# A change to a kernel

A Trainium2 kernel in raw Bass for eight cores. Each change is traced through the code before it is run; then its result is given, and at the end why.

## The inputs

The reference program's inputs, by name, type and shape, before any split over the cores:

~~~text
L0_attn_x: float32 [8, 4096, 1024]
L0_attn_bv_q: float32 [16, 64]
L0_attn_bv_k: float32 [16, 64]
L0_attn_bv_v: float32 [16, 64]
L0_ffn_w_gate: int32 [3072, 1024]
L0_ffn_w_up: int32 [3072, 1024]
L0_ffn_w_down: int32 [1024, 3072]
L1_attn_W_qkv: float32 [1024, 3072]
L1_attn_b_qkv: float32 [3072]
L1_attn_ln_w: float32 [1024]
L1_attn_ln_b: float32 [1024]
L1_ffn_packed_weight: int32 [262144]
L1_ffn_weight_scale: float32 [1]
L1_ffn_bias: float32 [1024]
~~~

## The kernel

This version passes the check below. Parts that the changes do not touch are left out, as marked.

~~~python
import numpy as np
import concourse.bass as bass
import concourse.mybir as mybir
import concourse.bass_utils as bass_utils
from contextlib import ExitStack
F32 = mybir.dt.float32
BF16 = mybir.dt.bfloat16
I32 = mybir.dt.int32
AF = mybir.ActivationFunctionType
ALU = mybir.AluOpType
AX = mybir.AxisListType
T = 4096
D = 1024
NB = 8
NH = 24
EPS = 1e-5
NF = 3
BANKS = 7
LOADS = 60
L_WD, L_QK, L_V, L_WT = 24, 48, 52, 56
# ... lines 21 to 26 stand in the diff
WRING = 5
JOBS = 8
SW = (128, 256, 384, 384, 256, 128)
# ... lines 30 to 33 left out
def attention_visits(b):
    n = 4 * b + 4
    first = 8 * sum(4 * i + 4 for i in range(b))
    out = []
    width = lambda p: 1 - p / 4 if p < 4 else 1
    due = {}
# ... lines 40 to 43 left out
    def sums(group):
        items = [("av", b, first + 4 * j + k) for j in group for k in range(4)]
        if (group[-1] + 1) % (b + 1) == 0:
            items.append(("oe", b, group[-1] // (b + 1)))
        return items, 0.2 + 0.9 * len(group)
    for r in range(4 * n):
        c, p = divmod(2 * r, n)
        items, time = [], 0.0
        if r in due:
            items, time = sums(due[r])
        behind = 6 if b else 4
# ... lines 55 to 68 stand in the diff
            for _, scored, items in attention_visits(b) for item in items]
def norm_items(stage, b):
    a, f, t = "a" + stage, "b" + stage, "t" + stage
# ... lines 72 to 74 left out
def dense_items(b):
    out = []
    for h in range(NH):
# ... lines 78 to 86 left out
    for kind, i in (("a2", 2), ("a2", 3), ("b2", 2), ("b2", 3), ("t2", 2), ("t2", 3)):
        out.append((1.4, (kind, b, i)))
    out += [(1.8, ("q", b, o)) for o in range(8)]
    out.append((1.8, ("r", b, 0)))
# ... lines 91 to 94 left out
def last_items():
    b = LAST
    half = lambda g: ([("q", b, 8 * g + o) for o in range(8)] + [("r", b, g)])
# ... lines 98 to 104 stand in the diff
    norm = lambda i: [("a2", b, i), ("a2", b, i + 1), ("b2", b, i), ("b2", b, i + 1)]
    t2 = lambda i: [("t2", b, i), ("t2", b, i + 1)]
# ... lines 107 to 125 stand in the diff
def prep_items(b):
    out = [("xl", b, i) for i in range(4)] if b != 1 else []
    for kind, i in (("pa", 0), ("pa", 1), ("pb", 0), ("pa", 2), ("pb", 1), ("pt", 0), ("pa", 3),
                    ("pb", 2), ("pt", 1), ("pb", 3), ("pt", 2), ("pt", 3)):
        out.append((kind, b, i))
    return out + [("ks", b, 0)]
def merged(*streams):
    return [item for _, item in merged_at(*streams)]
def merged_at(*streams):
    out = []
    for s, (lo, hi, items) in enumerate(streams):
        total, done = sum(cost for cost, _ in items) or 1.0, 0.0
        for n, (cost, item) in enumerate(items):
# ... lines 139 to 141 left out
def tensor_time(kind, b, i):
    if kind in ("a1", "b1", "t1") or kind in ("a2", "b2", "t2") and i > 1:
        return 1.0
    if kind == "s":
        return 9 * (BANDS if b < LAST else HALVES)[i][2] / 2300
    if kind in ("q", "r") and b == LAST:
        return 0.9
    if kind == "ot":
        return 0.5
    return {"pt": 0.5, "t1": 0.5, "t2": 0.5, "t3": 0.5, "pr": 1.8, "pc": 4.0, "g": 1.8, "u": 1.8,
            "y": 1.8, "q": 1.8, "r": 1.8, "v": 1.8, "o": 0.65, "z": 1.8}.get(kind, 0.0)
def placed(rest, visits):
    total = sum(tensor_time(*item) for item in rest)
    after = list(zip(visits, visits[1:]))
    gaps = lambda pace: [max(0.0, pace * one[1] - two[0]) for one, two in after]
    low, high = 0.0, 1000.0
    for _ in range(60):
# ... lines 159 to 172 stand in the diff
    seq = prep_items(0)[:4] + [("fa", 0, 0)] + prep_items(0)[4:]
    seq += [("w0", 0, 0), ("rc", 0, 0)] + [("wx", 0, n) for n in range(6)]
    seq += merged((0.0, 1.0, attention_items(0)), (0.9, 1.7, product), (1.001, 1.5, norm_items("1", 0)),
                  (1.3, 1.75, spread(prep_items(1))))
    streams = [(1.03, 1.35, spread([("wx", 0, n) for n in range(6, 12)])),
               (1.12, 1.28, spread([("tu", 0, i) for i in range(2)])),
# ... lines 179 to 197 stand in the diff
        return [LOADS * b + i]
    if b == LAST and kind == "q" and i > 7:
        return [LOADS * NB + (i - 8) // 2]
    if b == LAST and kind in ("v", "z") and i % 4:
        first = LOADS * NB + (4 if i % 4 == 1 else 8) + 8 * (kind == "z") + 2 * (i // 4)
        return [first, first + 1]
    if kind == "q":
        return [LOADS * b + L_QK + i // 2]
    if kind == "y":
        return [LOADS * b + L_WD + i]
    if kind in ("v", "z"):
        first = {"v": L_V + 2 * (i // 4), "z": L_WT + 2 * (i // 4)}[kind]
        return [LOADS * b + first, LOADS * b + first + 1]
    return []
class Use:
    def __init__(self, bank, turn):
        self.bank, self.turn, self.number = bank, turn, None
class Load:
    def __init__(self, which):
        self.which, self.slot, self.before, self.turn, self.last = which, None, None, 0, None
# ... lines 218 to 225 left out
        last = 1 + n % 2 if n < L_WD else 0
# ... lines 227 to 229 left out
class Plan:
    def __init__(self):
# ... lines 232 to 239 left out
        self.use, self.job, self.load = {}, {}, {}
        place = {item: n for n, item in enumerate(base)}
        left, turns, held, n = [-1] * BANKS, [0] * BANKS, [], 0
        scored = max(place[item] for item in base if item[0] == "qk")
        self.slice = {}
        def take(item):
            banks = BANKS if item[1] == LAST and place[item[0:3]] > scored + 8 else NF
            bank = min((k for k in range(banks) if k not in held), key=lambda k: left[k])
            self.use[item] = Use(bank, turns[bank])
            left[bank], turns[bank] = place[item[0:3]], turns[bank] + 1
# ... lines 250 to 260 stand in the diff
                if i % 6 == 5:
                    for k in (0, 1):
                        self.use["y", b, i - 5, k].number = n + k
                        left[held[k]] = place[item]
                    held, n = [], n + 1
                self.slice[item] = n
                n += 1
            if item[0] in NORMS:
                self.job[item] = len(self.job)
            for one in loads_of(*item):
                self.load.setdefault(one, Load(one)).last = item
        free = [None] * WRING
        turns = {}
        for one in self.load.values():
            one.slot = min(range(WRING), key=lambda s: -1 if free[s] is None else place[free[s].last])
            one.before, free[one.slot] = free[one.slot], one
            turns[one.slot, one.converts] = one.turn = turns.get((one.slot, one.converts), 0) + 1
# ... lines 278 to 288 stand in the diff
            kind = {"pa": "pb", "ap": "bp"}.get(kind, "b" + kind[1])
            assert place[kind, b, i] < place[jobs[n]]
        self.converted = {one.tile: one for one in self.load.values() if one.stores}
        todo = list(self.load.values())
        self.seq = []
        chunk, summed, stored, at = CHUNKS, -1, -1, -1
        for item in base:
            if item[0] == "w0":
                while todo[0].before is None:
# ... lines 298 to 315 left out
class Prog:
    def __init__(self, nc, es):
# ... lines 318 to 334 left out
        sb = lambda name, shape, dt: es.enter_context(nc.sbuf_tensor(name, shape, dt))
        self.con = {n: sb("c_" + n, [128, w], F32) for n, w in cols.items()}
        self.idf = sb("idf", [128, 128], F32)
        self.idb = sb("idb", [128, 128], BF16)
        self.tri2 = sb("tri2", [128, 2, 128], BF16)
        self.band = sb("band", [128, 384], BF16)
        self.half = sb("half", [128, 1], F32)
        self.b2 = [sb(f"b2{n}", [128, 8, 2], BF16) for n in "qk"]
        self.cq = sb("cq", [128, 8], F32)
# ... lines 344 to 351 stand in the diff
        assert CHUNKS == 8
        self.qh = [sb(f"qh{i}", [128, 512], BF16) for i in range(2)]
        self.at = [sb(f"at{i}", [128, 2, 512], BF16) for i in range(ATS)]
        self.aout = (self.x[2].bitcast(BF16).ap().rearrange("p i d -> p (i d)")
                     .rearrange("p (t n j) -> p t n j", t=8, n=8))
        self.of = [sb(f"of{i}", [128, 512], F32) for i in range(2)]
        self.xnt = [sb(f"xnt{i}", [128, D], BF16) for i in range(2)]
        self.xq = [sb(f"xq{i}", [128, D], BF16) for i in range(2)]
        self.fm = sb("fm", [128, 8, 512], BF16)
        self.fq = sb("fq", [128, 8, 512], BF16)
        self.sg = [sb(f"sg{i}", [128, 512], F32) for i in range(2)]
# ... lines 363 to 368 stand in the diff
        self.hk = self.h[:, 8192:12288].rearrange("p (c k) -> p c k", c=8)
        self.pki = self.fm.bitcast(I32).ap().rearrange("p c k -> p (c k)")
        self.tmp = self.xq[0].bitcast(I32)
        kl = self.kl.ap().rearrange("p c k -> p (c k)")
        self.unpacked = [kl[:, 0:2048], kl[:, 2048:4096]]
        self.vl = sb("vl", [128, 6, D], BF16)
        self.w = [sb(f"w{i}", [128, 2048], BF16) for i in range(WRING)]
        vl = self.vl.ap().rearrange("p t d -> p (t d)")
        klf = self.kl.ap().rearrange("p c k -> p (c k)")
# ... lines 378 to 386 left out
        self.cs = [sb(f"cs{i}", [128, 1], F32) for i in range(2)]
        self.inv = [sb(f"inv{i}", [128, 1], F32) for i in range(4)]
        ps = lambda name, shape, dt: es.enter_context(nc.psum_tensor(name, shape, dt))
        self.S = [ps(f"S{i}", [128, 2, 512], F32) for i in range(2)]
        self.O = ps("O", [128, 512], F32)
        self.F = [ps(f"F{i}", [128, 512], F32) for i in range(NF)]
        self.Fb = [f.bitcast(BF16)[:] for f in self.F]
        for S in self.S:
# ... lines 395 to 397 left out
        sem = lambda n: es.enter_context(nc.semaphore(n))
        self.ld, self.io, self.msk, self.sgn, self.scl = map(sem, "ld io msk sgn scl".split())
        self.ldr = sem("ldr")
        self.al, self.b2d, self.pcd, self.pce = map(sem, "al b2d pcd pce".split())
        self.ast = sem("ast")
        self.tun, self.tst = sem("tun"), [sem(f"tst{i}") for i in range(2)]
        self.xl = [sem(f"xl{i}") for i in range(4)]
        self.cl = [sem(f"cl{i}") for i in range(CHUNKS)]
        self.wl = [sem(f"wl{i}") for i in range(WRING)]
        self.wc = [sem(f"wc{i}") for i in range(WRING)]
# ... lines 408 to 414 stand in the diff
        self.qs, self.qk, self.sa, self.mk, self.av, self.oe = map(sem, "qs qk sa mk av oe".split())
        self.ls, self.lv, self.la, self.lp, self.vb, self.xb = map(sem, "ls lv la lp vb xb".split())
        self.kvt = sem("kvt")
        self.qb = sem("qb")
        self.sd, self.pl, self.zs, self.xd, self.ch, self.cn, self.pb = map(sem, "sd pl zs xd ch cn pb".split())
# ... lines 420 to 430 stand in the diff
        if b == LAST:
            return self.fq[:].rearrange("p c k -> p (c k)")[:, s0:s0 + n]
        return self.h[:, 6656 + s0:6656 + s0 + n]
    def centred(self, n):
# ... lines 435 to 441 stand in the diff
        e.wait_ge(sem, value)
def wait_free(e, G, u):
    wait(e, G.fr[u.bank], u.turn)
def wait_freed(e, G, item):
    u = G.plan.use[item]
    e.wait_ge(G.fr[u.bank], u.turn + 1)
def wait_filled(e, G, item):
    number = G.plan.slice[item] if item[0] == "y" else G.plan.use[item].number
    e.wait_ge(G.pf, number + 1)
def wait_weights(e, G, load):
    one = G.plan.load[load]
    e.wait_ge((G.wc if one.converts else G.wl)[one.slot], 16 * one.turn)
def wait_slot(e, G, one):
    if one.before is not None:
        wait_filled(e, G, one.before.last)
        if one.before.stores:
            e.wait_ge(G.wst[one.slot], 16 * one.before.stored)
def sync_program(G, e):
    P = G.plan
    back, names = set(), list(G.cin)
    for kind, b, i in P.seq:
        if kind == "xl":
            wait(e, G.ost, 64 * (b - 2))
# ... lines 465 to 476 left out
        elif kind == "ks" and b > 1:
            for n in range(4):
                wait_freed(e, G, ("pt", b, n))
            e.dma_start(out=G.kvd[:, b, :, 0:512].rearrange("c p k -> p c k"),
                        in_=G.keys(b)).then_inc(G.kvs, 16)
# ... lines 482 to 498 left out
        elif kind == "wl" and not P.load[i].converts:
# ... lines 500 to 512 left out
            elif one.n < L_WT:
                first = P.converted[one.tile]
                e.wait_ge(G.wst[first.slot], 16 * first.stored)
# ... lines 516 to 521 left out
        for load in loads_of(kind, b, i):
            one = P.load[load]
            if one.stores and load not in back:
                wait_weights(e, G, load)
                e.dma_start(out=G.wb[one.tile], in_=G.w[one.slot][:]).then_inc(G.wst[one.slot], 16)
                back.add(load)
    e.wait_ge(G.ost, 64 * NB)
def gpsimd_program(G, e):
    P = G.plan
    def rstd(item):
        J = P.job[item]
# ... lines 533 to 542 left out
    e.memset(G.half[:], -0.5).then_inc(G.io, 1)
    e.wait_ge(G.io, 2)
    for item in P.seq:
        kind, b, i = item
        if kind in NORMS:
# ... lines 548 to 554 left out
        elif kind == "b3":
            e.wait_ge(*((G.ch, 6 * (4 * b + i) + 1) if b < LAST else (G.cn, i + 1)))
            e.tensor_tensor(out=G.x[b % 3][:, i, :], in0=G.x[b % 3][:, i, :], in1=G.con["bias"][:],
                            op=ALU.add).then_inc(G.pb, 1)
# ... lines 559 to 569 left out
        elif kind == "ks" and b < 2:
            e.wait_ge(G.vb, 4 * b + 4)
            e.dma_start(out=G.kvd[:, b, :, 512:1024].rearrange("c p d -> p c d"),
                        in_=G.values(b).rearrange("p c i d -> p c (i d)")).then_inc(G.vst0, 16)
# ... lines 574 to 580 stand in the diff
            for name in list(G.cin)[G.ncols:]:
                e.dma_start(out=G.con[name][:], in_=G.cin[name][:]).then_inc(G.ldr, 16)
            e.dma_start(out=G.pki, in_=G.pk[:]).then_inc(G.ldr, 16)
def scalar_program(G, a):
    P = G.plan
    def attend(b, g):
        _, c, p = P.step[g]
        n = 512 - 128 * p if p < 4 else 512
        a.wait_ge(G.qk, g + 1)
        wait(a, G.av, g - ATS + 1)
        a.activation(out=G.at[g % ATS][:, :, 0:n], in_=G.S[g % 2][:, :, 0:n], func=AF.Sigmoid,
                     scale=0.5).then_inc(G.sa, 1)
# ... lines 593 to 596 left out
    for item in P.seq:
        kind, b, i = item
# ... lines 599 to 601 left out
        if kind == "b3" and b == LAST:
            J = P.job["a3", b, i]
            a.wait_ge(G.lv, J + 1)
            a.activation(out=G.centred(4 * b + i)[0], in_=G.x[b % 3][:, i, :], func=AF.Identity,
                         bias=G.mv[J % JOBS][:, 0:1], scale=-1.0).then_inc(G.cn, 1)
            continue
        if kind not in ("pr", "g", "q", "r", "o") and (kind != "t3" or b < LAST):
            continue
        u = P.use[item]
        F, freed = G.F[u.bank], G.fr[u.bank]
        a.wait_ge(G.pf, u.number + 1)
# ... lines 613 to 616 left out
        elif kind == "g":
            if i > 1 or b:
                wait_freed(a, G, ("u", b if i > 1 else b - 1, (i - 2) % NH))
            a.activation(out=G.sg[i % 2][:], in_=F[:], func=AF.Sigmoid,
                         scale=1.0 / 127.0).then_inc(G.sd, 1)
        elif kind == "q":
            if b == 0 and i == 0:
                a.wait_ge(G.pcd, 5)
            o, lo, n = (i, 0, 512) if b < LAST else (i % 8, i // 8 * 256, 256)
            if b == LAST and i == 0:
                wait_filled(a, G, ("y", b, 11))
            if b == LAST and i == 8:
                wait_filled(a, G, ("y", b, 23))
            a.activation(out=G.h[:, o * 512 + lo:o * 512 + lo + n], in_=F[:, 0:n], func=AF.Identity,
                         bias=G.cq[:, o:o + 1], scale=1.0 / 512.0).then_inc(freed, 1)
        elif kind == "t3":
            a.activation(out=G.fm[:, :, i * 128:(i + 1) * 128],
                         in_=G.Fb[u.bank][:, 0:1024].rearrange("p (c k) -> p c k", c=8), func=AF.Copy
# ... lines 635 to 646 stand in the diff
                         ).then_inc(freed, 1)
def tensor_program(G, t):
    P = G.plan
    def scores(b, g):
        _, c, p = P.step[g]
        if b and p % 4 == 0:
            t.wait_ge(G.cl[g // 4 % CHUNKS], 16 * (g // 4 // CHUNKS))
        if p == 0:
            t.wait_ge(G.qs, 8 * b + c + 1)
        wait(t, G.sa, g - 1)
        q0 = 128 * p if p < 4 else 0
        keys, Q = G.kv[g // 4 % CHUNKS] if b else G.fq[:, c, :], G.qh[c % 2]
        for h in (0, 1):
            r = slice(64 * h, 64 * h + 64)
            mm = t.matmul(G.S[g % 2][:, h, 0:512 - q0], keys[r, p % 4 * 128:p % 4 * 128 + 128],
                          Q[r, q0:512], start=True, stop=True)
        mm.then_inc(G.qk, 1)
    def sums(b, g):
        _, c, p = P.step[g]
        m = 8 * b + c
        t.wait_ge(G.sa, g + 1)
        if p < 4:
            t.wait_ge(G.mk, 4 * m + p + 1)
        if p == 0:
            wait(t, G.oe, m)
        q0 = 128 * p if p < 4 else 0
        values = G.kv[g // 4 % CHUNKS][:, 512 + p % 4 * 128:640 + p % 4 * 128] if b else (
            G.vst[:, c, p, :])
        for h in (0, 1):
            mm = t.matmul(G.O[64 * h:64 * h + 64, q0:512], values[:, 64 * h:64 * h + 64],
                          G.at[g % ATS][:, h, 0:512 - q0], start=p == 0, stop=p == 4 * b + 3,
                          tile_position=(0, 64 * h))
        mm.then_inc(G.av, 1)
    def turn_bf16(part, u):
        for c in range(8):
            mm = t.transpose(G.Fb[u.bank][:, c * 128:(c + 1) * 128], part(c), G.idb[:])
        mm.then_inc(G.pf, 1)
    def turn_f32(src, u):
        for i in range(4):
            mm = t.transpose(G.F[u.bank][:, i * 128:(i + 1) * 128], src[:, i * 128:(i + 1) * 128],
                             G.idf[:])
# ... lines 688 to 710 stand in the diff
            for j in range(4):
                h0 = (n % 6 * 4 + j) * 512 + i * 128
                mm = t.matmul(G.F[u.bank][:], G.h[:, h0:h0 + 128],
                              weights(load)[:, j * 512:j * 512 + 512],
                              start=n % 6 == 0 and j == 0, stop=n % 6 == 5 and j == 3)
            if k or n % 6 == 5:
                mm.then_inc(G.pf, 1)
    def turned(b, dc):
        k0 = 4 * b % 6 * 128
# ... lines 720 to 722 left out
    def product(n, u):
        it, jh = divmod(n, 2)
        for oc in range(8):
            wq, wk = G.wq_at[it // 2], G.wk_at[oc // 2]
            w0, k0 = (it % 2 * 8 + oc) * 128, oc % 2 * 1024 + jh * 512
            mm = t.matmul(G.F[u.bank][:], wq[:, w0:w0 + 128], wk[:, k0:k0 + 512], start=oc == 0,
                          stop=oc == 7)
        mm.then_inc(G.pf, 1)
    def bias_products(u):
        bq, bk = G.b2
        F = G.F[u.bank]
        for n in range(8):
            for oc in range(8):
                k0 = oc % 2 * 1024 + n * 128
                t.matmul(F[:, 2 * n:2 * n + 2], G.wk_at[oc // 2][:, k0:k0 + 128], bq[:, oc, :],
                         start=oc == 0, stop=oc == 7)
            for oc in range(8):
                w0 = (n % 2 * 8 + oc) * 128
                t.matmul(F[:, 16 + 2 * n:18 + 2 * n], G.wq_at[n // 2][:, w0:w0 + 128], bk[:, oc, :],
                         start=oc == 0, stop=oc == 7)
        for n in range(16):
# ... lines 744 to 756 stand in the diff
                mm = t.matmul(G.F[u.bank][0:1, lo:hi], G.wtk[:, dc:dc + 1], keys, start=dc == 0 and lo == 0,
                              stop=dc == 7 and hi == (512 if half is None else 256))
        mm.then_inc(G.pf, 1)
    def band_scores(b, i, u):
        j, q0, width = (BANDS if b < LAST else HALVES)[i]
        k0 = (4 * b - 2 + j) % 6 * 128
        for dc in range(8):
            mm = t.matmul(G.F[u.bank][:, 0:width], G.kl[:, dc, k0:k0 + 128],
                          G.h[:, dc * 512 + q0:dc * 512 + q0 + width], start=dc == 0, stop=False)
        mm = t.matmul(G.F[u.bank][:, 0:width], G.ones[:], G.srow[:, q0:q0 + width], start=False,
                      stop=True)
        mm.then_inc(G.pf, 1)
    def band_sums(b, i, half, u):
        tiles = G.banded(b, i)
        for n, (j, s0) in enumerate(tiles):
            mm = t.matmul(G.F[u.bank][:], G.masked(b, s0, 128),
# ... lines 773 to 792 stand in the diff
            turn_bf16(lambda c: G.values(b)[:, c, i, :], u)
        elif kind in ("t1", "t2"):
            k = 8 * b + 4 * (kind == "t2") + i
# ... lines 796 to 798 left out
        elif kind == "t3":
            t.wait_ge(G.qb, 4 * b + i + 1)
            wait_free(t, G, u)
            turn_bf16(lambda c: G.xq[i % 2][:, c * 128:(c + 1) * 128], u)
        elif kind == "ot":
            t.wait_ge(G.oe, 8 * b + i + 1)
# ... lines 805 to 816 stand in the diff
            wait_free(t, G, u)
            product(i, u)
# ... lines 819 to 821 left out
            bias_products(u)
        elif kind == "r":
# ... lines 824 to 839 stand in the diff
            wait_freed(t, G, ("r", b, half))
            wait_free(t, G, u)
            band_scores(b, i, u)
        elif kind == "o":
            if b < LAST:
# ... lines 845 to 847 left out
                wait_freed(t, G, ("v", b, 4 + i // 2))
                wait_freed(t, G, ("s", b, (2, 3, 6, 7)[i // 2]))
# ... lines 850 to 859 stand in the diff
    def statistics(item, row):
        J = P.job[item]
# ... lines 862 to 869 left out
    def normalise(item, out, row, done):
        J = P.job[item]
# ... lines 872 to 878 stand in the diff
        z, zi = G.centred(n)
        v.wait_ge(G.lp, J + 1)
        c0 = 6 * n if b < LAST else 24 * LAST + 5 * i - 1
        if b < LAST:
            v.tensor_scalar(out=z, in0=G.x[b % 3][:, i, :], scalar1=mean, scalar2=None,
                            op0=ALU.subtract).then_inc(G.ch, 1)
            v.wait_ge(G.ch, c0 + 1)
        else:
            v.wait_ge(G.cn, i + 1)
        v.reduce_max(out=mx[:], in_=z, axis=AX.X, apply_absolute_value=True).then_inc(G.ch, 1)
        v.wait_ge(G.ch, c0 + 2)
        v.tensor_scalar(out=am[:], in0=mx[:], scalar1=rs, scalar2=1e-5, op0=ALU.mult,
                        op1=ALU.max).then_inc(G.ch, 1)
        v.wait_ge(G.ch, c0 + 3)
        v.reciprocal(out=ri[:], in_=am[:]).then_inc(G.ch, 1)
        v.tensor_scalar(out=G.inv[n % 4][:], in0=am[:], scalar1=con["wsc"][:], scalar2=1.0 / 127.0,
                        op0=ALU.mult, op1=ALU.mult)
# ... lines 896 to 901 stand in the diff
        v.wait_ge(G.ch, c0 + 6)
        if n > 1:
            wait_filled(v, G, ("t3", (n - 2) // 4, (n - 2) % 4))
        v.tensor_scalar(out=G.xq[n % 2][:], in0=zi, scalar1=127.0, scalar2=None,
                        op0=ALU.min).then_inc(G.qb, 1)
    def wait_filled_tile(k):
        if k > 1:
            v.wait_ge(G.pf, P.t_use(k - 2) + 1)
    def unpack(n):
        half, g = divmod(n, 2)
        out = G.unpacked[n % 2].rearrange("p (c s r) -> p c s r", c=4, s=2)
        wait(v, G.tst[n % 2], 16 * (n // 2))
        if n == 0:
            G.values_stored(v, 1)
        for k in range(4):
            s, c = divmod(k, 2)
            pk = G.pki[:, 1024 * g + 512 * c:1024 * g + 512 * c + 512]
            wait(v, G.tun, 8 * n + 2 * k)
# ... lines 920 to 926 left out
    for out, val, op in ((G.idf[:], 0.0, ALU.is_equal), (G.idb[:], 0.0, ALU.is_equal),
                         (G.tri2[:, 0, :], 0.0, ALU.is_ge), (G.tri2[:, 1, :], 0.0, ALU.is_ge)):
        v.tensor_scalar(out=out, in0=G.iot[:, 0:128], scalar1=val, scalar2=None,
                        op0=op).then_inc(G.msk, 1)
    v.tensor_scalar(out=G.band[:, 0:256], in0=G.iot[:, 0:256], scalar1=0.0, scalar2=None,
# ... lines 932 to 939 stand in the diff
        if kind == "pa":
            v.wait_ge(*((G.x1l[i], 16) if b == 1 else (G.xl[i], 16 * max(b, 1))))
# ... lines 942 to 951 left out
        elif kind == "qs":
# ... lines 953 to 966 left out
            elif i == 0:
                for n in range(4):
                    wait_freed(v, G, ("pt", 0, n))
            if 8 * b + i > 1:
                v.wait_ge(G.qk, P.unit_end[8 * b + i - 2] + 1)
            v.tensor_scalar(out=G.qh[i % 2][:], in0=G.kv[g // 4 % CHUNKS][:, 0:512] if b else G.fq[:, i, :],
                            scalar1=con["bvq"][:, i:i + 1], scalar2=None,
                            op0=ALU.mult).then_inc(G.qs, 1)
        elif kind == "qk":
            if P.step[i][2] < 4:
                at = G.at[i % ATS][:, :, 0:128]
                v.wait_ge(G.sa, i + 1)
                v.tensor_tensor(out=at, in0=at, in1=G.tri2[:], op=ALU.mult).then_inc(G.mk, 1)
        elif kind == "oe":
            m = 8 * b + i
            v.wait_ge(G.av, P.unit_end[m] + 1)
            if m > 1:
                wait_filled(v, G, ("ot", (m - 2) // 8, (m - 2) % 8))
            v.tensor_scalar(out=G.of[i % 2][:], in0=G.O[:], scalar1=con["bvv"][:, i:i + 1],
                            scalar2=None, op0=ALU.mult).then_inc(G.oe, 1)
        elif kind == "a1":
            wait_freed(v, G, ("ot", b, 7))
# ... lines 989 to 992 left out
        elif kind in ("b1", "b2"):
# ... lines 994 to 1000 left out
        elif kind == "bp":
            n, J = 4 * b + i, P.job["ap", b, i]
            z = G.centred(n)[0]
# ... lines 1004 to 1009 left out
                                   op0=ALU.mult, op1=ALU.add).then_inc(G.xd, 1)
        elif kind == "a3":
# ... lines 1012 to 1018 stand in the diff
                part = x[:, 2 * (i // 12) + k, i // 6 % 2 * 512:i // 6 % 2 * 512 + 512]
                v.wait_ge(G.pf, u.number + 1)
                v.scalar_tensor_tensor(out=part, in0=G.F[u.bank][:], scalar=1.0 / 127.0, in1=part,
                                       op0=ALU.mult, op1=ALU.add).then_inc(G.fr[u.bank], 1)
        if kind not in USES_BANK or kind in ("pr", "q", "r", "o") or kind == "t3" and b == LAST:
            continue
        u = P.use[item]
# ... lines 1026 to 1034 stand in the diff
            fm, k0 = G.fq if kind == "t1" else G.fm, i * 128
            if kind == "t2":
                fm, k0 = G.kl, (4 * b + i) % 6 * 128
# ... lines 1038 to 1045 stand in the diff
            one = lambda n: F[:, n:n + 16].rearrange("p (c k) -> p c k", k=2)
            v.tensor_copy(out=G.cq[:], in_=one(0)[:, :, 0]).then_inc(G.pcd, 1)
            v.tensor_copy(out=G.wtf[:], in_=one(16)[:, :, 0]).then_inc(G.pcd, 1)
            v.tensor_copy(out=G.bb[:], in_=F[0:1, 32:34]).then_inc(G.pcd, 1)
# ... lines 1050 to 1052 left out
            v.scalar_tensor_tensor(out=G.bb[:, 1:2], in0=G.bb[:, 0:1], scalar=1.0, in1=G.bb[:, 1:2],
# ... lines 1054 to 1061 left out
        elif kind == "ot":
            part = x[:, :, i * 128:(i + 1) * 128]
            v.tensor_tensor(out=part, in0=part, in1=F[:].rearrange("p (i d) -> p i d", i=4),
                            op=ALU.add).then_inc(freed, 1)
        elif kind == "g":
            v.wait_ge(G.sd, NH * b + i + 1)
# ... lines 1068 to 1075 left out
        elif kind == "v":
            half = i // 4
# ... lines 1078 to 1080 left out
        elif kind == "s":
# ... lines 1082 to 1084 left out
            v.tensor_tensor(out=G.masked(b, SO[j] + beyond, width), in0=F[:, 0:width],
                            in1=G.band[:, m0:m0 + width], op=ALU.mult).then_inc(freed, 1)
        elif kind == "z":
            n, half = 4 * b + i % 4, i // 4
            part = x[:, i % 4, half * 512:half * 512 + 512]
            v.wait_ge(G.pb, n + 1)
            v.scalar_tensor_tensor(out=part, in0=F[:], scalar=G.inv[n % 4][:], in1=part,
                                   op0=ALU.mult, op1=ALU.add).then_inc(freed, 1)
# ... lines 1093 to 1099 stand in the diff
                block.sync(lambda e: sync_program(G, e))
                block.gpsimd(lambda e: gpsimd_program(G, e))
                block.scalar(lambda a: scalar_program(G, a))
                block.tensor(lambda t: tensor_program(G, t))
                block.vector(lambda v: vector_program(G, v))
        _NC.append(nc)
    return _NC[0]
def _stage_consts(inputs):
    f32 = np.float32
    g = lambda k: np.asarray(inputs[k])
    rows = lambda a: np.ascontiguousarray(np.broadcast_to(a.astype(f32).reshape(1, -1), (128, a.size)))
# ... lines 1111 to 1143 left out
~~~

## The check

Each version is built for the chip and then run in the instruction-level simulator with its race detector on. The run must end, and the outputs must be finite and agree with the reference within bounds. A version can fail by a data race, a semaphore race, a deadlock, NaN or inf, wrong values, a read of memory that it has not written, or a refusal by the build. The simulator fills memory that was never written with NaN and refuses most reads of bytes that still belong to an earlier tile.

## Change 1, to the kernel above

~~~diff
--- before.py
+++ after.py
@@ -21,6 +21,7 @@
 TILES = 44
 LAST = NB - 1
 LEAD = 0.06
+AHEAD = (0.06,)*8
 CHUNKS = 8
 ATS = 6
 GROUP = 1
@@ -55,14 +56,17 @@
         if 2 * r > behind and (2 * r - behind) % n == 0:
             items.append(("ot", b, (2 * r - behind) // n - 1))
             time += 0.5
-        if r == 0:
+        if r == 0 and b < 2:
             items.append(("qs", b, 0))
-        if p == n - 2 and c < 7:
-            items.append(("qs", b, c + 1))
+        if p == n - 2 and (c < 7 or 0 < b < LAST):
+            items.append(("qs", b, c + 1) if c < 7 else ("qs", b + 1, 0))
         g = first + 2 * r
         both = width(p) + width(p + 1)
-        out.append((time + 0.1 + 0.23 * both, both, items + [("qk", b, g), ("qk", b, g + 1)]))
-    last = sums(due[4 * n + 1])[0] + [("ot", b, 7)]
+        items += [("qk", b, g), ("qk", b, g + 1)]
+        if r == 0 and b > 1:
+            items.append(("ot", b - 1, 7))
+        out.append((time + 0.1 + 0.23 * both, 0.4 + 0.8 * both, items))
+    last = sums(due[4 * n + 1])[0] + ([("ot", b, 7)] if b in (0, LAST) else [])
     return out + [(0.0, 0.0, [("ot", b, 6)] + last if n == 4 else last)]
 def attention_items(b):
     return [(scored / 2, item) if item[0] == "qk" else (0.0, item)
@@ -98,7 +102,7 @@
     v = lambda i: [("v", b, i), ("v", b, 4 + i)]
     values = lambda g: [("v", b, 4 * h + 2 * g + k) for h in (0, 1) for k in (0, 1)]
     sums = lambda i: [("o", b, 2 * i), ("o", b, 2 * i + 1), ("ap", b, i)]
-    chain = lambda i: [("bp", b, i), ("a3", b, i), ("b3", b, i)]
+    chain = lambda i: [("bp", b, i), ("a3", b, i), ("b3", b, i), ("c3", b, i)]
     turn = lambda i: [("t3", b, i)]
     rows = lambda i: [("z", b, i), ("z", b, 4 + i), ("st", b, i)]
     y = lambda lo, hi: [("y", b, n) for n in range(lo, hi)]
@@ -107,19 +111,27 @@
     s = lambda *js: [("s", b, j) for j in js]
     return (y(0, 13) + norm(0) + y(13, 16) + t2(0) + half(0) + s(0, 1, 2) + v(0) + sums(0)
             + y(16, 20) + chain(0) + y(20, 24) + norm(2) + v(1) + s(3) + sums(1) + turn(0) + rows(0) + t2(2) + half(1) + chain(1)
-            + s(4, 5, 6) + v(2) + sums(2) + turn(1) + s(7) + v(3) + sums(3) + [("bp", b, 2)] + rows(1) + [("a3", b, 2), ("bp", b, 3), ("b3", b, 2), ("a3", b, 3)]
-            + turn(2) + [("b3", b, 3)] + rows(2) + turn(3) + rows(3))
+            + s(4, 5, 6) + v(2) + sums(2) + turn(1) + s(7) + v(3) + sums(3) + [("bp", b, 2)] + rows(1) + [("a3", b, 2), ("bp", b, 3), ("b3", b, 2), ("c3", b, 2), ("a3", b, 3)]
+            + turn(2) + [("b3", b, 3), ("c3", b, 3)] + rows(2) + turn(3) + rows(3))
 def late_items(b):
     out = []
-    for s in range(7):
+    for s in range(8):
+        if s < 4:
+            out += [(1.0, ("o", b, 2 * s)), (1.0, ("o", b, 2 * s + 1))]
         if 2 <= s < 6:
-            out.append((2.0, ("b3", b, s - 2)))
+            out.append((1.5, ("b3", b, s - 2)))
+        if 3 <= s < 7:
+            out.append((1.0, ("t3", b, s - 3)))
+        if 1 <= s < 5:
+            out.append((1.5, ("bp", b, s - 1)))
+        if 2 <= s < 6:
+            out.append((1.0, ("c3", b, s - 2)))
+        if 1 <= s < 5:
+            out.append((1.5, ("a3", b, s - 1)))
         if s < 4:
-            out += [(1.0, ("o", b, 2 * s)), (1.0, ("o", b, 2 * s + 1)), (1.0, ("ap", b, s))]
-        if 1 <= s < 5:
-            out += [(1.5, ("bp", b, s - 1)), (1.5, ("a3", b, s - 1))]
-        if s >= 3:
-            out += [(1.0, ("t3", b, s - 3)), (1.0, ("z", b, s - 3))]
+            out.append((1.0, ("ap", b, s)))
+        if 3 <= s < 7:
+            out.append((1.0, ("z", b, s - 3)))
     for i in range(4):
         out += [(1.0, ("z", b, 4 + i)), (0.0, ("st", b, i))]
     return out
@@ -159,14 +171,23 @@
         pace = (low + high) / 2
         low, high = (pace, high) if sum(gaps(pace)) < total else (low, pace)
     out, due, time = [], 0.0, 0.0
-    rest = list(rest)
+    rest = [(item, tensor_time(*item)) for item in rest]
     for (_, _, items), gap in zip(visits, gaps(pace) + [0.0]):
-        while rest and time + tensor_time(*rest[0]) / 2 < due:
-            time += tensor_time(*rest[0])
-            out.append(rest.pop(0))
+        while rest:
+            item, cost = rest[0]
+            whole = item[0] not in SPLIT or cost < tensor_time(*item)
+            if time + cost * (0.5 if whole else 0.75) < due:
+                time += cost
+                out.append(rest.pop(0)[0])
+            elif not whole and time + cost / 4 < due:
+                time += cost / 2
+                out.append(("h" + item[0], *item[1:]))
+                rest[0] = (item, cost / 2)
+            else:
+                break
         out += items
         due += gap
-    return out + rest
+    return out + [item for item, _ in rest]
 def order():
     spread = lambda items: [(1.0, i) for i in items]
     product = [(1.8, ("pr", 0, n)) for n in range(16)] + [(4.0, ("pc", 0, 0))]
@@ -179,19 +200,22 @@
                (1.46, 1.54, spread([("tu", 0, i) for i in range(2, 4)]))]
     for b in range(NB):
         if b > 1:
-            streams.append((b - 0.5, b - 0.15 - LEAD, spread(prep_items(b))))
+            start = b - AHEAD[b - 1]
+            streams.append((start - 0.45, start - 0.12, spread(prep_items(b))))
         if b:
             streams.append((b + 1 - LEAD + 0.002, b + 1.002, norm_items("1", b)))
         streams.append((b + 1, b + 2 if b < LAST else b + 1.57, dense_items(b)))
         streams.append((b + 2, b + (2.36 if b < LAST - 1 else 2.5), late_items(b) if b < LAST else spread(last_items())))
     rest = merged_at(*streams)
     for b in range(1, NB):
-        lo = 1.12 if b == 1 else b - LEAD
-        part = [item for at, item in rest if lo <= at < b + 1 - LEAD]
-        seq += [item for at, item in rest if (b - LEAD if b > 1 else 0.0) <= at < lo]
+        lo, hi = 1.12 if b == 1 else b - AHEAD[b - 1], b + 1 - AHEAD[b]
+        part = [item for at, item in rest if lo <= at < hi]
+        seq += [item for at, item in rest if at < lo] if b == 1 else []
         seq += placed(part, attention_visits(b))
-    return seq + [item for at, item in rest if at >= NB - LEAD]
+    return seq + [item for at, item in rest if at >= hi]
 USES_BANK = ("pt", "ot", "pr", "pc", "t1", "g", "u", "t2", "q", "r", "v", "s", "o", "t3", "z")
+SPLIT = ("g", "u", "y", "q", "v", "z")
+HALF = tuple("h" + kind for kind in SPLIT)
 NORMS = ("pa", "a1", "a2", "ap", "a3")
 def loads_of(kind, b, i):
     if kind in ("g", "u"):
@@ -250,11 +274,15 @@
             return bank
         for item in base:
             kind, b, i = item
+            if kind in HALF and kind != "hy":
+                assert not held
+                take((kind[1:], b, i))
             if kind in USES_BANK:
-                take(item)
+                if item not in self.use:
+                    take(item)
                 self.use[item].number = n
                 n += 1
-            if kind == "y" and i % 6 == 0:
+            if kind in ("y", "hy") and i % 6 == 0 and not held:
                 held = [take(("y", b, i, 0))]
                 held.append(take(("y", b, i, 1)))
             if kind == "y":
@@ -278,11 +306,11 @@
             if one.stores:
                 turns[one.slot] = one.stored = turns.get(one.slot, 0) + 1
         for b in range(NB - 1):
-            assert place["o", b, 7] < place["u", b + 1, 13] and place["b3", b, 3] < place["u", b + 1, 16]
+            assert all(place["c3", b, k] < place["u", b + 1, 4 * u] for k, u in enumerate((2, 4, 5)))
+            assert b > NB - 4 or place["ks", b + 2, 0] < place["o", b, 6] < place["c3", b, 3] < place["pt", b + 3, 0]
+            assert place["o", b, 7] < place["u", b + 1, 13]
             assert place["v", b, 7] < place["t3", b, 0] < place["z", b, 7] < place["t2", b + 1, 0]
             assert place["u", b, NH - 1] < place["t1", b + 1, 0]
-            assert b == 0 or place["u", b - 1, NH - 1] < place["pt", b + 1, 0]
-            assert b == 0 or place["ks", b + 1, 0] < place["t1", b, 0]
         jobs = list(self.job)
         for n in range(JOBS, len(jobs)):
             kind, b, i = jobs[n - JOBS]
@@ -344,8 +372,8 @@
         self.wtk = sb("wtk", [128, 8], BF16)
         self.wtf = sb("wtf", [128, 8], F32)
         self.bb = sb("bb", [1, 2], F32)
-        self.srow = sb("srow", [1, 512], BF16)
-        self.ones = sb("ones", [1, 128], BF16)
+        self.srow = sb("srow", [128, 512], BF16)
+        self.ones = sb("ones", [128, 128], BF16)
         self.x = [sb(f"x{i}", [128, 4, D], F32) for i in range(3)]
         self.vst = sb("vst", [128, 8, 4, 128], BF16)
         self.kv = [sb(f"kv{i}", [128, 1024], BF16) for i in range(CHUNKS)]
@@ -363,6 +391,7 @@
         self.h = sb("h", [128, NH * 512], BF16)
         self.hf, self.hi = self.h.bitcast(F32), self.h.bitcast(I32)
         self.iot = self.sg[0]
+        self.kst = sb("kst", [128, 8, 512], BF16)
         self.kl = sb("kl", [128, 8, 6 * 128], BF16)
         klf = self.kl.ap().rearrange("p c k -> p (c k)")
         self.vkl = klf[:, 0:4096].rearrange("p (c i d) -> p c i d", c=8, i=4)
@@ -408,7 +437,7 @@
         self.wst = [sem(f"wst{i}") for i in range(WRING)]
         self.wx = [sem(f"wx{i}") for i in range(12)]
         self.x1l = [sem(f"x1l{i}") for i in range(4)]
-        self.kst, self.vst0 = sem("kst"), sem("vst0")
+        self.kss, self.vst0 = sem("kss"), sem("vst0")
         self.kvs, self.ost = sem("kvs"), sem("ost")
         self.pf = sem("pf")
         self.fr = [sem(f"fr{i}") for i in range(BANKS)]
@@ -420,11 +449,11 @@
     def values(self, b):
         return self.vkl if b == 1 else self.vst[:]
     def keys_stored(self, e, b):
-        e.wait_ge(*((self.kst, 16 * (b + 1)) if b < 2 else (self.kvs, 16 * (b - 1))))
+        e.wait_ge(*((self.kss, 16 * (b + 1)) if b < 2 else (self.kvs, 16 * (b - 1))))
     def values_stored(self, e, b):
         e.wait_ge(*((self.vst0, 16 * (b + 1)) if b < 2 else (self.kvt, 16 * (b - 1))))
     def keys(self, b):
-        return self.hk if b == 1 else self.fq[:]
+        return self.hk if b == 1 else self.kst[:] if b else self.fq[:]
     def banded(self, b, i):
         return [(j, SO[j] + 128 * (i - max(j - 2, 0))) for j in (i, i + 1, i + 2) if b or j > 1]
     def masked(self, b, s0, n):
@@ -435,7 +464,10 @@
         if n // 4 == LAST:
             row = self.x[(LAST + 1) % 3]
             return row[:, n % 4, :], row.bitcast(I32)[:, n % 4, :]
-        z0 = 4096 + n % 2 * 1024
+        if n % 4 == 3:
+            kst = self.kst[:].rearrange("p c k -> p (c k)")
+            return kst.bitcast(F32)[:, 0:1024], kst.bitcast(I32)[:, 0:1024]
+        z0 = (2048, 4096, 5120)[n % 4]
         return self.hf[:, z0:z0 + 1024], self.hi[:, z0:z0 + 1024]
 def wait(e, sem, value):
     if value > 0:
@@ -574,7 +606,7 @@
             for n in range(4):
                 wait_freed(e, G, ("pt", b, n))
             e.dma_start(out=G.kvd[:, b, :, 0:512].rearrange("c p k -> p c k"),
-                        in_=G.keys(b)).then_inc(G.kst, 16)
+                        in_=G.keys(b)).then_inc(G.kss, 16)
         elif kind == "wx":
             e.dma_start(out=G.wb[L_WD + i], in_=G.wd[i]).then_inc(G.wx[i], 16)
         elif kind == "rc":
@@ -635,12 +667,14 @@
                          ).then_inc(freed, 1)
         elif kind == "r":
             lo, n = (0, 512) if b < LAST else (256 * i, 256)
-            a.activation(out=G.srow[:, lo:lo + n], in_=F[0:1, 0:n], func=AF.Identity, bias=G.bb[:, 1:2],
+            a.activation(out=G.srow[0:1, lo:lo + n], in_=F[0:1, 0:n], func=AF.Identity, bias=G.bb[:, 1:2],
                          scale=1.0 / 512.0).then_inc(freed, 1)
         elif kind == "o":
             n, z0 = 4 * b + i // 2, i % 2 * 512
             if b < LAST:
-                wait(a, G.qb, n - 1)
+                wait(a, G.qb, 4 * b)
+                if i == 6:
+                    G.keys_stored(a, b + 2 if b < LAST - 1 else LAST)
             elif i == 0:
                 a.wait_ge(G.ost, 64 * LAST)
             a.activation(out=G.centred(n)[0][:, z0:z0 + 512], in_=F[:], func=AF.Copy
@@ -688,23 +722,25 @@
         mm.then_inc(G.pf, 1)
     def weights(load):
         return G.w[P.load[load].slot]
-    def features(load, w0, u):
-        for dc in range(8):
+    def features(load, w0, u, part):
+        for dc in part:
             mm = t.matmul(G.F[u.bank][:], weights(load)[:, w0 + dc * 128:w0 + dc * 128 + 128],
                           G.fq[:, dc, :], start=dc == 0, stop=dc == 7)
-        mm.then_inc(G.pf, 1)
-    def token_rows(tile, loads, u):
-        for dc in range(8):
+        if dc == 7:
+            mm.then_inc(G.pf, 1)
+    def token_rows(tile, loads, u, part):
+        for dc in part:
             if dc % 4 == 0:
                 wait_weights(t, G, loads[dc // 4])
             mm = t.matmul(G.F[u.bank][:], tile(dc),
                           weights(loads[dc // 4])[:, dc % 4 * 512:dc % 4 * 512 + 512],
                           start=dc == 0, stop=dc == 7)
-        mm.then_inc(G.pf, 1)
-    def down(b, n):
+        if dc == 7:
+            mm.then_inc(G.pf, 1)
+    def down(b, n, part):
         load = LOADS * b + L_WD + n
         wait_weights(t, G, load)
-        for k in (0, 1):
+        for k in [p // 4 for p in part[::4]]:
             u, i = P.use["y", b, n - n % 6, k], 2 * (n // 12) + k
             if n % 6 == 0:
                 wait_free(t, G, u)
@@ -744,13 +780,14 @@
             mm = t.matmul(F[0:1, 32:34], bq[:, n // 2, n % 2:n % 2 + 1], bk[:, n // 2, :],
                           start=n == 0, stop=n == 15)
         mm.then_inc(G.pf, 1)
-    def scored(b, load, half, w0, u):
-        for dc in range(8):
+    def scored(b, load, half, w0, u, part):
+        for dc in part:
             for keys, lo, hi in turned(b, dc) if half is None else ((turned(b, dc)[half][0], 0, 256),):
                 mm = t.matmul(G.F[u.bank][:, lo:hi], weights(load)[:, w0 + dc * 128:w0 + dc * 128 + 128],
                               keys, start=dc == 0 and lo == 0, stop=dc == 7 and hi == (512 if half is None
                                                                                        else 256))
-        mm.then_inc(G.pf, 1)
+        if dc == 7:
+            mm.then_inc(G.pf, 1)
     def row(b, half, u):
         for dc in range(8):
             for keys, lo, hi in turned(b, dc) if half is None else ((turned(b, dc)[half][0], 0, 256),):
@@ -773,20 +810,26 @@
                           G.vl[:, (4 * b - 2 + j) % 6, half * 512:half * 512 + 512], start=n == 0,
                           stop=n == len(tiles) - 1)
         mm.then_inc(G.pf, 1)
-    t.wait_ge(G.msk, 7)
+    t.wait_ge(G.msk, 9)
+    begun = None
     for item in P.seq:
         kind, b, i = item
+        part = range(8)
+        if kind in HALF:
+            kind, part, begun = kind[1:], range(4), (kind[1:], b, i)
+        elif item == begun:
+            part, begun = range(4, 8), None
         if kind == "qk":
             scores(b, i)
         elif kind == "av":
             sums(b, i)
         elif kind == "y":
-            if i == 0:
-                wait_freed(t, G, ("u", b, NH - 1))
-            down(b, i)
+            if i < 6 and part[0] == 0:
+                wait_freed(t, G, ("u", b, 4 * i + 3))
+            down(b, i, part)
         if kind not in USES_BANK:
             continue
-        u, loads = P.use[item], loads_of(*item)
+        u, loads = P.use[kind, b, i], loads_of(kind, b, i)
         if kind == "pt":
             t.wait_ge(G.vb, 4 * b + i + 1)
             wait_free(t, G, u)
@@ -805,12 +848,13 @@
             wait_free(t, G, u)
             turn_f32(G.of[i % 2], u)
         elif kind in ("g", "u"):
-            if kind == "g" and i == 0:
-                for n in range(4):
-                    wait_freed(t, G, ("t1", b, n))
-            wait_weights(t, G, loads[0])
-            wait_free(t, G, u)
-            features(loads[0], 1024 * (kind == "u"), u)
+            if part[0] == 0:
+                if kind == "g" and i == 0:
+                    for n in range(4):
+                        wait_freed(t, G, ("t1", b, n))
+                wait_weights(t, G, loads[0])
+                wait_free(t, G, u)
+            features(loads[0], 1024 * (kind == "u"), u, part)
         elif kind == "pr":
             if i == 0:
                 t.wait_ge(G.al, 128)
@@ -824,16 +868,18 @@
             wait_free(t, G, u)
             row(b, i if b == LAST else None, u)
         elif kind == "q":
-            if i % 8 == 0:
-                for n in range(4) if b < LAST else (i // 4, i // 4 + 1):
-                    wait_freed(t, G, ("t2", b, n))
-            wait_weights(t, G, loads[0])
-            wait_free(t, G, u)
-            scored(b, loads[0], i // 8 if b == LAST else None, 1024 * (i % 2), u)
+            if part[0] == 0:
+                if i % 8 == 0:
+                    for n in range(4) if b < LAST else (i // 4, i // 4 + 1):
+                        wait_freed(t, G, ("t2", b, n))
+                wait_weights(t, G, loads[0])
+                wait_free(t, G, u)
+            scored(b, loads[0], i // 8 if b == LAST else None, 1024 * (i % 2), u, part)
         elif kind == "v":
-            wait_free(t, G, u)
+            if part[0] == 0:
+                wait_free(t, G, u)
             k0 = (4 * b + i % 4) % 6 * 128
-            token_rows(lambda dc: G.kl[:, dc, k0:k0 + 128], loads, u)
+            token_rows(lambda dc: G.kl[:, dc, k0:k0 + 128], loads, u, part)
         elif kind == "s":
             half = i // 4 if b == LAST else 0
             wait_freed(t, G, ("q", b, 8 * half + 7))
@@ -850,10 +896,11 @@
             wait_free(t, G, u)
             band_sums(b, i // 2, i % 2, u)
         elif kind == "z":
-            wait_freed(t, G, ("t3", b, i % 4))
-            wait_free(t, G, u)
+            if part[0] == 0:
+                wait_freed(t, G, ("t3", b, i % 4))
+                wait_free(t, G, u)
             k0 = i % 4 * 128
-            token_rows(lambda dc: G.fm[:, dc, k0:k0 + 128], loads, u)
+            token_rows(lambda dc: G.fm[:, dc, k0:k0 + 128], loads, u, part)
 def vector_program(G, v):
     P = G.plan
     con = G.con
@@ -872,7 +919,7 @@
         v.wait_ge(G.lp, J + 1)
         v.tensor_scalar(out=out, in0=row, scalar1=G.mv[J % JOBS][:, 0:1], scalar2=G.rs[J % JOBS][:],
                         op0=ALU.subtract, op1=ALU.mult).then_inc(done, 1)
-    def quantise(b, i):
+    def scale(b, i):
         n, J = 4 * b + i, P.job["a3", b, i]
         mean, rs = G.mv[J % JOBS][:, 0:1], G.rs[J % JOBS][:]
         mx, am, ri, cs = G.mx[n % 2], G.am[n % 2], G.ri[n % 2], G.cs[n % 2]
@@ -896,6 +943,11 @@
         v.wait_ge(G.ch, c0 + 4)
         v.tensor_scalar(out=cs[:], in0=ri[:], scalar1=rs, scalar2=127.0 if b < LAST else -127.0,
                         op0=ALU.mult, op1=ALU.mult).then_inc(G.ch, 1)
+    def clip(b, i):
+        n = 4 * b + i
+        c0 = 6 * n if b < LAST else 24 * LAST + 5 * i - 1
+        cs = G.cs[n % 2]
+        z, zi = G.centred(n)
         v.wait_ge(G.ch, c0 + 5)
         v.tensor_scalar(out=zi, in0=z, scalar1=cs[:], scalar2=-128.0, op0=ALU.mult,
                         op1=ALU.max).then_inc(G.ch, 1)
@@ -932,8 +984,11 @@
                     op0=ALU.is_ge).then_inc(G.msk, 1)
     v.tensor_scalar(out=G.band[:, 256:384], in0=G.iot[:, 0:128], scalar1=-1.0, scalar2=None,
                     op0=ALU.is_le).then_inc(G.msk, 1)
-    v.memset(G.ones[:], 1.0).then_inc(G.msk, 1)
-    v.wait_ge(G.msk, 7)
+    v.memset(G.ones[:], 0.0).then_inc(G.msk, 1)
+    v.memset(G.srow[:], 0.0).then_inc(G.msk, 1)
+    v.wait_ge(G.msk, 8)
+    v.memset(G.ones[0:1, :], 1.0).then_inc(G.msk, 1)
+    v.wait_ge(G.msk, 9)
     for item in P.seq:
         kind, b, i = item
         x = G.x[b % 3]
@@ -1012,7 +1067,9 @@
             v.wait_ge(G.xd, 4 * b + i + 1)
             statistics(item, x[:, i, :])
         elif kind == "b3":
-            quantise(b, i)
+            scale(b, i)
+        elif kind == "c3":
+            clip(b, i)
         elif kind == "y" and i % 6 == 5:
             for k in (0, 1):
                 u = P.use["y", b, i - 5, k]
@@ -1026,9 +1083,8 @@
         F, Fb, freed = G.F[u.bank], G.Fb[u.bank], G.fr[u.bank]
         v.wait_ge(G.pf, u.number + 1)
         if kind == "pt":
-            if b > 1:
-                G.keys_stored(v, 0 if b == 2 else b - 1)
-                wait_freed(v, G, ("u", b - 2, NH - 1))
+            if b > 2:
+                G.keys_stored(v, b - 1)
             v.tensor_copy(out=G.keys(b)[:, :, i * 128:(i + 1) * 128],
                           in_=Fb[:, 0:1024].rearrange("p (c k) -> p c k", c=8)).then_inc(freed, 1)
         elif kind in ("t1", "t2", "t3"):
@@ -1038,8 +1094,8 @@
                 if b == 0 and i == 0:
                     v.wait_ge(G.tst[0], 32)
                     v.wait_ge(G.tst[1], 32)
-            if kind == "t1" and i == 0:
-                G.keys_stored(v, b + 1 if 0 < b < NB - 1 else 0)
+            if kind == "t1" and b == i == 0:
+                G.keys_stored(v, 0)
             v.tensor_copy(out=fm[:, :, k0:k0 + 128],
                           in_=Fb[:, 0:1024].rearrange("p (c k) -> p c k", c=8)).then_inc(freed, 1)
         elif kind == "pc":
@@ -1093,7 +1149,7 @@
 _NC = []
 def _get_nc():
     if not _NC:
-        nc = bass.Bass("TRN2", target_bir_lowering=False)
+        nc = bass.Bass("TRN2", target_bir_lowering=False, dynamic_dma_scratch_size=8192)
         with ExitStack() as es:
             G = Prog(nc, es)
             with nc.Block() as block:
~~~

### Trace

1. Hunks in order.
   - `AHEAD` is added. Visits change: `qs(b+1,0)` moves into block b's last visit for b ≥ 1, `ot(b-1,7)` moves into block b's first visit for b > 1, and the visit times change.
   - `last_items` and `late_items` gain `c3`.
   - `placed` splits items of `SPLIT` into `h*` and whole items, and `order` uses `AHEAD`.
   - `Plan` takes banks at the first half, and its assertions change.
   - `srow` and `ones` grow to 128 rows. `kst` becomes a buffer, and its old semaphore is renamed `kss`.
   - `keys` and `centred` move, and so do the waits of `o`.
   - Tensor helpers take `part`. `quantise` becomes `scale` plus `clip`. The memsets, the `pt` and `t1` waits, and the DMA scratch size change.

2. Does each `ot` and `qs` still occur once? Block 0 keeps `ot(0,7)` in `last`. `ot(1,7)` to `ot(6,7)` stand at r = 0 of blocks 2 to 7, and block 7 keeps its own in `last`. In `placed`, `due` is 0 at the first visit, so `0 + cost < 0` is false and nothing of `rest` precedes it. `a1(b-1)`, which waits for `ot(b-1,7)`, therefore comes after it. `qs(0,0)` and `qs(1,0)` stand at r = 0. `qs(2,0)` stands at block 1's last visit: n = 8, r = 31, p = 6, c = 7. Each occurs once. The waits of `qs` on `cl` are in lines left out.

3. Where do the centred rows lie? `z0` = 2048, 4096 and 5120 in fp32 are bf16 columns 4096–6143, 8192–10239 and 10240–12287 of `h`. `q` holds 0–4095 and the masked scores hold 6656–8191, so these are disjoint. The next block's `u` overwrites them at tiles 8, 16 and 20, and the new assertion puts `c3` before exactly `u` 8, 16 and 20. The late costs sum to 46 and `c3(b,0)` ends near 14, that is 0.11 of a block, ahead of tile 8 by any likely dense cost.

4. Is `kst` shared safely? It is 128 × 4096 bf16, 8 KiB per partition, and the centred row takes the first 4 KiB. Scalar at i = 6 runs `G.keys_stored(a, b + 2 ...)`: b = 0 waits `kvs` ≥ 16, b = 5 waits 96, and b = 6 waits 96 again. Before any `o(b)` with b < LAST, scalar waits `qb` ≥ 4b, so the previous clip has finished. `c3(b,3) < pt(b+3,0)` is asserted, and `pt` for b > 2 waits for the DMA of b-1. Those lines close the buffer against scalar's writes and the key DMA. The scratch cut offsets the 8 KiB; the Trainium skill does not say whether 8192 suffices for these DMAs.

5. Do `scale` and `clip` keep the counter? b3 reaches `ch` = 6n+5 and `clip` waits `c0 + 5`. In `late_items` c3(n) precedes b3(n+1), so `cs[n % 2]` is not overwritten, and the extra `t3(s-3)` between b3(n) and c3(n) waits on an earlier `qb`. This closes.

6. `ones` is memset to 0 and `srow` to 0. `wait_ge(G.msk, 8)` covers both before row 0 is set to 1, and tensor waits for 9. Scalar writes only row 0. The K = 128 product therefore reads written bytes, and its extra rows are zero.

7. Does splitting `g`, `u`, `q`, `v` and `z` keep bank and number? `take((kind[1:], b, i))` runs at the half, and `left[bank]` is the place of the second half, so an `ot` between takes another bank. `number` is set at the second half. The helpers increment `pf` only when `dc == 7`, in the second half. An `ot` between gets number n and its own increment makes `pf` = n + 1. Agreed.

8. Does `y` agree too? `for k in [p // 4 for p in part[::4]]` gives k = 0 for the half and k = 1 for the rest. For n % 6 < 5 only k = 1 increments, which is right. For n = 5, 11, 17 or 23 the line is `if k or n % 6 == 5: mm.then_inc(G.pf, 1)`, so k = 0 increments `pf` in the half `hy`. `Plan` numbers both at the whole item: `self.use["y", b, i - 5, k].number = n + k`. If nothing counted stands between, both agree.

9. Can something counted stand between? `placed` appends `("hy", ...)`, and when the second part is not due it breaks and runs `out += items`. A visit's items hold `ot` once per n/2 visits. Take n = 100 before `hy(b,5)`: tensor's k = 0 part makes `pf` 101. `ot` has number 100, so vector waits for 101 and is released by the `y` increment, before the transposes of `ot`. `ot` then makes 102, and k = 1 makes 103. Vector reads the `ot` bank while tensor writes it, which the Trainium skill's PSUM page describes as a collision. No other wait on vector's `ot` path covers it: `wait_free` and `oe` are tensor's waits.

10. How likely is that place? Only fifth-position `y` items matter: four per block over seven placed blocks. A visit boundary inside the middle half of a `y` (0.25 to 0.75 of 1.8) splits it. Eight `ot` visits fall in about 190 units of work, so each such `y` is hit with probability near 8 × 0.9 / 190 ≈ 0.04, about one over 28. The exact places depend also on the costs in lines 78 to 86 and 91 to 94, left out, so the hit cannot be settled. No assertion excludes it: `assert not held` exempts `hy`.

11. Other waits of `y`: it reads `h` tiles 4(n % 6) to 4(n % 6) + 3, and for i < 6 waits for `u` 4i + 3. Later groups reuse those tiles. Closed.

12. Weighing: the moved buffers and the clip are closed by printed waits and assertions. The open fault is the early `pf` increment of a split sixth `y` with an `ot` between its halves. It is met deterministically if the plan places one so, and about one such place is expected. The forecast is a data race on an F bank between the `ot` transposes and vector's read, with a pass still well possible if no placement hits.

Verdict before the run: it fails with a data race (chance of passing: 45 in 100).

### Result

The version failed with a data race.

~~~text
PsumBankConflict: PSUM bank conflict (core 0): DVE READ(F1) and the earlier PE WRITE(F1) both use PSUM bank 6, partitions 0-31, and nothing orders them: the earlier instruction is PE instruction #5826 and engine DVE is only synchronized with PE instructions through #5814.
Prior Instruction I-15945 :  PE Matmult out=[dt.float32@F1_set+384:[[512, 128], [1, 128]]] in=[dt.float32@idf_set:[[128, 128], [1, 128]], dt.float32@of1_set+384:[[512, 128], [1, 128]]] start_tensor_calc=True stop_tensor_calc=True is_transpose=True tile_size=(128, 128) tile_position=(0, 0)  update:S[pf]++1
Current Instruction I-29024 : DVE TensorTensor out=[dt.float32@x1_set+640:[[4096, 128], [1024, 4], [1, 128]]] in=[dt.float32@x1_set+640:[[4096, 128], [1024, 4], [1, 128]], dt.float32@F1_set:[[512, 128], [1, 512]]] op=AluOpType.add  update:S[fr1]++1
~~~

## Trying a fix

Step 9 found this fault. PE #5826 is the last `ot` transpose, `of1_set+384` into `F1`; DVE's `ot` add reads `F1` while ordered only through #5814, likely the `hy` matmul whose early `pf` increment `Plan` had not numbered. Numbering it at `hy` keeps the split.

~~~diff
--- before.py
+++ after.py
@@ -286,10 +286,17 @@
                 held = [take(("y", b, i, 0))]
                 held.append(take(("y", b, i, 1)))
+            if kind == "hy" and i % 6 == 5:
+                self.use["y", b, i - 5, 0].number = n
+                n += 1
             if kind == "y":
                 if i % 6 == 5:
+                    first, second = (self.use["y", b, i - 5, k] for k in (0, 1))
+                    if first.number is None:
+                        first.number = n
+                        n += 1
+                    second.number = n
                     for k in (0, 1):
-                        self.use["y", b, i - 5, k].number = n + k
                         left[held[k]] = place[item]
-                    held, n = [], n + 1
+                    held = []
                 self.slice[item] = n
                 n += 1
~~~

A split sixth `y` now counts its first increment at `hy` and its second at `y`; an unsplit one keeps its two consecutive numbers. An `ot` between them waits for its own transposes. `slice` still names the second increment, and both banks stay held until `y`. Bank choice and space do not change. The remaining risk is a later fault hidden by this one, in the moved rows, the split loads or the smaller DMA scratch. Chance of passing: 79 in 100.

The patched version passed the check.

The run confirms that the two-step numbering ends the reported conflict and lets the kernel pass; the patched version was not run on a chip. The patch cures the fault: the numbers now follow the order of the increments. It adds no wait and keeps every split, so no part of the change is given up. The other helpers that take `part` increment `pf` only at `dc == 7`, so no second place needs mending. That #5814 is the half `y` stays likely.

## Why change 1 failed

A counting wait identifies an instruction only if numbering follows increment order; `v.wait_ge(G.pf, u.number + 1)` rests on that. Before the change `down` issued both increments within one item, so no `ot` came between. The Trainium skill's PSUM page says a TensorE write meeting a VectorE read on one bank and quadrant raises an error and mostly gives the reader wrong data, so on a chip the order is unsafe wherever they overlap (not run).

The trace in hindsight. The forecast was right. Step 9 decided it, and its worked counts hold.

Step 3 is off in a detail: "`c3(b,0)` ends near 14". The costs before it sum to 14, and its own 1.0 ends it at 15 of 46. The finding does not rest on it.

Step 10's chance was an estimate resting on left-out lines. The failing run, with the pass once only the numbering was changed, bears out that at least one `ot` falls between the halves of a sixth `y`. Step 4's doubt about the 8192-byte scratch is answered for the simulator only, by the patched version. Step 2 left the `cl` waits of `qs` to unprinted lines.

To carry over. When a work item that increments a shared counting semaphore is split so that others can run between its parts, check that the plan numbers each increment at the part that issues it, and run the count by hand with a foreign item in between.
